# A change to a kernel

A Trainium2 kernel in raw Bass. Each change is traced through the code before it is run; then its result is given, and at the end why.

## The inputs

From the reference program:

~~~python
kernel_name = 'mk_macaron_d1_jaxref_r8_6ac093'
~~~

The reference program's inputs, by name, type and shape:

~~~text
L0_attn_x: float32 [1, 2048, 256]
L0_attn_ln1_w: float32 [256]
L0_attn_ln1_b: float32 [256]
L0_attn_ln2_w: float32 [256]
L0_attn_ln2_b: float32 [256]
L0_attn_time_decay: float32 [256]
L0_attn_time_first: float32 [256]
L0_attn_tmk: float32 [256]
L0_attn_tmv: float32 [256]
L0_attn_tmr: float32 [256]
L0_attn_Wk: float32 [256, 256]
L0_attn_Wv: float32 [256, 256]
L0_attn_Wr: float32 [256, 256]
L0_attn_Wo: float32 [256, 256]
L0_attn_cmk: float32 [256]
L0_attn_cmr: float32 [256]
L0_attn_Wck: float32 [1024, 256]
L0_attn_Wcv: float32 [256, 1024]
L0_attn_Wcr: float32 [256, 256]
L0_ffn_lut: float32 [16]
L0_ffn_gate_idx: int32 [688, 256]
L0_ffn_up_idx: int32 [688, 256]
L0_ffn_down_idx: int32 [256, 688]
~~~

## The kernel

This version passes the check below. Parts that the changes do not touch are left out, as marked.

~~~python
from contextlib import ExitStack
import concourse.bass as bass
from concourse import mybir
P = 128
F32 = mybir.dt.float32
F32R = mybir.dt.float32r
I32 = mybir.dt.int32
ALU = mybir.AluOpType
ACT = mybir.ActivationFunctionType
T, C, I, H = 2048, 256, 688, 1024
EPS = 1e-5
NEG_INF = -1e38
CT = 256
NC = T // CT
TT = CT // P
KC = C // P
W = TT * C
IP = 3
KI = 2 * IP
ILAST = I - (KI - 1) * P
IFULL = (KI - 1) * P
UPROW = 64
assert ILAST <= UPROW and UPROW + ILAST <= P
KH = H // P
HP = KH // 2
HID = KH + 2
LUT = 16
PARAMS = ["ln1_w", "ln1_b", "ln2_w", "ln2_b", "time_decay", "time_first", "tmk", "tmv", "tmr", "cmk", "cmr"]
SQUARE = ["Wk", "Wv", "Wr", "Wo", "Wcr"]
LOOP0, LOOP1 = 4, NC
def need(eng, sem, value):
    if isinstance(value, int) and value <= 0:
        return
    eng.wait_ge(sem, value)
def upto(per, index, count):
    if isinstance(count, int) and count <= 0:
        return 0
    return per * (count - 1) + index + 1
def build(nc, x, params, lut, idx_gate, idx_up, idx_down, square, wck, wcv, out):
    with ExitStack() as ctx:
        def sb(name, shape, dt=F32):
            return ctx.enter_context(nc.sbuf_tensor(name, [P, *shape], dt))
        def sem(name):
            return ctx.enter_context(nc.semaphore(name))
        gu = [[ctx.enter_context(nc.psum_tensor(f"gu{i}{j}", [P, 2, CT], F32)) for j in range(2)] for i in range(2)]
        bankA = ctx.enter_context(nc.psum_tensor("bankA", [P, 2, CT], F32))
        bankB = ctx.enter_context(nc.psum_tensor("bankB", [P, 2, CT], F32))
        bankC = ctx.enter_context(nc.psum_tensor("bankC", [P, 2, CT], F32))
        bankT = ctx.enter_context(nc.psum_tensor("bankT", [P, 2, CT], F32))
# ... lines 50 to 68 left out
        hval = sb("hval", [2, W])
        hid = [sb(f"hid{s}", [HID, CT], F32R) for s in ("_hi", "_lo")]
        x1 = sb("x1", [TT, C])
        EARLY = len(SQUARE) * W + KC * H + KH * C + W
        with nc.sbuf_tensor("early", [P, EARLY], F32) as early:
# ... lines 74 to 86 left out
        DECODE = 2 * KC * I + KI * C + 2 * 8 * W
        region = sb("region", [DECODE])
        at = [0]
        def take(*shape):
            n = 1
            for s in shape:
                n *= s
            v = region[:, at[0]:at[0] + n]
            at[0] += n
            if len(shape) == 2:
                v = v.rearrange("p (a b) -> p a b", a=shape[0])
            if len(shape) == 3:
                v = v.rearrange("p (a b c) -> p a b c", a=shape[0], b=shape[1])
            return v
# ... lines 101 to 130 left out
        l_par, l_lut, l_dn, l_raw = (sem(f"l_{n}") for n in ("par", "lut", "dn", "raw"))
        l_idx = [sem(f"l_idx{p}") for p in range(IP)]
        s_x, s_out = sem("s_x"), sem("s_out")
        g_ident, g_clear, g_leaf, g_wlo, g_raw = (sem(f"g_{n}") for n in ("ident", "clear", "leaf", "wlo", "raw"))
# ... lines 135 to 137 left out
        g_ve, g_pw, g_rs = [[sem(f"g_{n}{k}") for k in range(4)] for n in ("ve", "pw", "rs")]
        g_mr = [sem(f"g_mr{k}") for k in range(4)]
        g_y, g_x12, g_x1k = sem("g_y"), sem("g_x12"), sem("g_x1k")
        a_z = [sem(f"a_z{k}") for k in range(4)]
        a_zh = {k: sem(f"a_zh{k}") for k in (0, 3)}
        v_zl = {k: sem(f"v_zl{k}") for k in (0, 3)}
        p_t = [sem(f"p_t{k}") for k in range(4)]
        p_gu, a_sil, v_h, a_hh, g_hl = ([sem(f"{n}{s}") for s in "AC"] for n in ("p_gu", "a_sil", "v_h", "a_hh", "g_hl"))
        p_dn = [sem(f"p_dn{s}") for s in "AC"]
        v_hl = [sem(f"v_hl{s}") for s in "AC"]
        v_x1, v_out = sem("v_x1"), sem("v_out")
        a_cy1, a_xn1, v_dx1 = sem("a_cy1"), sem("a_xn1"), sem("v_dx1")
        v_xm, a_xmh, v_xml = sem("v_xm"), sem("a_xmh"), sem("v_xml")
        p_k, p_v, p_r = sem("p_k"), sem("p_v"), sem("p_r")
        v_cyw, v_pp, v_ng, a_er, a_re, a_ex = (sem(n) for n in ("v_cyw", "v_pp", "v_ng", "a_er", "a_re", "a_ex"))
        v_m, v_ab, v_n1, v_n2, g_d1, v_n, g_dn, v_de, v_rc, v_at, v_atl = (
            sem(n) for n in ("v_m", "v_ab", "v_n1", "v_n2", "g_d1", "v_n", "g_dn", "v_de", "v_rc", "v_at", "v_atl"))
        a_ath = sem("a_ath")
        p_wo, v_x2 = sem("p_wo"), sem("v_x2")
        a_cy2, a_xn2, v_dx2 = sem("a_cy2"), sem("a_xn2"), sem("v_dx2")
        v_cm, a_cmh, v_cml = sem("v_cm"), sem("a_cmh"), sem("v_cml")
        p_cr, a_th = sem("p_cr"), sem("a_th")
        p_ck, a_rl, v_h2, a_h2h, g_h2l = (sem(n) for n in ("p_ck", "a_rl", "v_h2", "a_h2h", "g_h2l"))
        p_cv, v_t3, v_x3 = sem("p_cv"), sem("v_t3"), sem("v_x3")
        def pcol(name, k):
            return par[:, PARAMS.index(name), k:k + 1]
        def flat(t):
            return t[:].rearrange("p a b -> p (a b)") if len(t.shape) == 3 else t
        def ck_bank(p):
            return gu[BANKS[TILES.index(("M", p))]][p % 2]
        TILES = [("M", 0), ("M", 1), ("M", 2), ("M", 3), ("A", 0), ("A", 1), ("A", 2), ("C", 0), ("C", 1), ("C", 2)]
        BANKS = [0, 0, 1, 1, 0, 1, 0, 1, 0, 1]
        SLOTS = [i % 2 for i in range(len(TILES))]
        PLACES = [1, 2, 3, 4, 0, 1, 2, 3, 4, 0]
        LAG = {"A": 0, "M": 2, "C": 2}
        def hid_at(stage, k):
            return 2 * PLACES[TILES.index((stage, k // 2))] + k % 2
        def hid_pair(tile):
            q = 2 * PLACES[TILES.index(tile)]
            return slice(q, q + 2)
        def last_user(slot_of, tile, it):
            i = TILES.index(tile)
            for back, js in ((0, range(i - 1, -1, -1)), (1, range(len(TILES) - 1, -1, -1))):
                for j in js:
                    c = it - back - LAG[TILES[j][0]]
                    there = 0 <= c < NC if isinstance(c, int) else True
                    if slot_of[j] == slot_of[i] and there:
                        return TILES[j], c
            return None
        def product_of(stage, p, count):
            return {"A": v_h[0], "C": v_h[1], "M": v_h2}[stage], upto(HP if stage == "M" else IP, p, count)
        DVE_LO = {"A": (0,), "C": (0, 2), "M": ()}
        def lo_of(stage, p, count):
            pairs = HP if stage == "M" else IP
            mine = DVE_LO[stage] if p in DVE_LO[stage] else [q for q in range(pairs) if q not in DVE_LO[stage]]
            done = {"A": (v_hl[0], g_hl[0]), "C": (v_hl[1], g_hl[1]), "M": (None, g_h2l)}[stage][0 if p in DVE_LO[stage] else 1]
            return done, upto(len(mine), list(mine).index(p), count)
        def wait_slot(eng, slot_of, tile, it, done):
            before = last_user(slot_of, tile, it)
            if before is not None:
                (stage, p), c = before
                need(eng, *done(stage, p, c + 1))
        slices = []
        for p in range(IP):
            c0, c1 = p * 2 * P, min((p + 1) * 2 * P, I)
            whole = [(w_gate[i][:, :, c0:c1], 0, c1 - c0) for i in range(2)]
# ... lines 204 to 208 left out
            slices.append((idx_gu[:, 1, :, c0:c1], parts, c1 - c0, l_idx[p]))
        for p in range(IP):
            parts = [[(w_down[i][:, 2 * p:2 * p + 2, :], 0, C) for i in range(2)]]
            slices.append((idx_dn[:, 2 * p:2 * p + 2, :], parts, C, l_dn))
        NSL = len(slices)
        ACT_LEAVES = 4
# ... lines 215 to 217 left out
        NRAW, NSQ = len(raws), len(SQUARE)
        BETWEEN = {4: 0, 6: 1, 8: 2}
        def two(t, cols, c0=0, c1=None):
            return t[:, 0:2 * cols].rearrange("p (k c) -> p k c", k=2)[:, :, c0:c1]
        block = ctx.enter_context(nc.Block())
        @block.sync
        def _(sp):
            sp.dma_start(lutb[:], lut).then_inc(l_lut, 16)
            def load_x(a):
                need(sp, v_x1, a)
                sp.dma_start(x_in[:], x[bass.ds(a * CT, CT), :].rearrange("(t p) c -> p t c", p=P)).then_inc(s_x, 16)
            for p in range(IP):
                c0, c1 = p * 2 * P, min((p + 1) * 2 * P, I)
                for m, idx in enumerate((idx_gate, idx_up)):
# ... lines 232 to 244 left out
            def store(d):
                sp.wait_ge(v_out, d + 1)
                sp.dma_start(out[bass.ds(d * CT, CT), :].rearrange("(t p) c -> p t c", p=P), out_sb).then_inc(s_out, 16)
# ... lines 248 to 257 left out
        def _(pe):
            def product(parts, lo_waits, terms):
                for half in range(2):
                    if half == 1:
                        for s, v in lo_waits:
                            pe.wait_ge(s, v)
                    for n, (o, weight, acts, stationary) in enumerate(terms):
                        for w, x in (((0, 0), (1, 0)) if half == 0 else ((0, 1),)):
                            l, m = (weight[w], acts[x]) if stationary == "weight" else (acts[x], weight[w])
                            first = half == 0 and n == 0 and w == 0 and parts[0]
                            last = half == 1 and n == len(terms) - 1 and parts[1]
                            mm = pe.matmul(o, l, m, start=first, stop=last, skip_group_check=True)
                return mm
            def feat(bank, weight, cols, acts):
                return [(bank[:, i, :], [u[:, k, c0:c0 + P] for u in weight], [h[:, k, :] for h in acts], "weight")
                        for i, c0 in enumerate(cols) for k in range(KC)]
            def tok(bank, weight, acts, tiles, rows=P):
                return [(bank[:, t, :], [u[0:rows, kw, :] for u in weight],
                         [h[0:rows, ka, t * P:(t + 1) * P] for h in acts], "acts")
                        for kw, ka in tiles for t in range(TT)]
            def transposes(k, c, src, free_sem, free_count):
                pe.wait_ge(a_z[k], c + 1)
                need(pe, free_sem, free_count)
                for t in range(TT):
                    for f in range(KC):
                        mm = pe.transpose(bankT[:, f, t * P:(t + 1) * P], src[:, t, f * P:(f + 1) * P], ident[:])
                mm.then_inc(p_t[k], 1)
            def time_mix(b, j):
                bank, done, free_sem, count = (
                    (bankA, p_k, a_th, b),
                    (bankB, p_v, v_x1, b + 1),
                    (bankC, p_r, v_out, b - 1))[j]
                pe.wait_ge(a_xmh, upto(3, j, b + 1))
                need(pe, free_sem, count)
                product((True, True), [(v_xml, upto(3, j, b + 1))],
                        feat(bank, [w[:, j] for w in w_sq], (0, P), [h[:, j] for h in mix])).then_inc(done, 1)
            def cv(c, free_sem, count):
                pe.wait_ge(free_sem, count)
                for g in range(HP):
                    pe.wait_ge(a_h2h, upto(HP, g, c + 1))
                    mm = product((g == 0, g == HP - 1), [(g_h2l, upto(HP, g, c + 1))],
                                 tok(bankA, w_cv, hid, [(k, hid_at("M", k)) for k in (2 * g, 2 * g + 1)]))
                mm.then_inc(p_cv, 1)
            def gate_up(tile, c, it):
                s, p = "AC".index(tile[0]), tile[1]
                bank, z = gu[BANKS[TILES.index(tile)]], (z0, z3)[s]
                wait_slot(pe, BANKS, tile, it, product_of)
                lo_waits = [(v_zl[(0, 3)[s]], c + 1)] if p == 0 else []
                cols = (2 * p * P, (2 * p + 1) * P)
                if p < IP - 1:
                    product((True, True), lo_waits, feat(bank[0], w_gate, cols, z))
                    mm = product((True, True), [], feat(bank[1], w_up, cols, z))
                else:
                    product((True, False), lo_waits, feat(bank[0], w_gate, cols[:1], z))
                    packed = [(bank[0][0:UPROW + ILAST, 1, :], [u[:, k, IFULL:] for u in w_gate], [h[:, k, :] for h in z],
                               "weight") for k in range(KC)]
# ... lines 314 to 316 left out
            def down(s, c, bank, pairs):
                for p in pairs:
                    pe.wait_ge(a_hh[s], upto(IP, p, c + 1))
                    at = [(k, hid_at("AC"[s], k)) for k in (2 * p, 2 * p + 1)]
                    terms = tok(bank, w_down, hid, at) if p < IP - 1 else (
                        tok(bank, w_down, hid, at[:1]) + tok(bank, w_down, hid, at[1:], ILAST))
                    mm = product((p == 0, p == IP - 1), [lo_of("AC"[s], p, c + 1)], terms)
                if pairs[-1] == IP - 1:
                    mm.then_inc(p_dn[s], 1)
            def att_out(b, free_sem, count):
                pe.wait_ge(a_ath, b + 1)
                pe.wait_ge(free_sem, count)
                product((True, True), [(v_atl, b + 1)], tok(bankA, [w[:, 3] for w in w_sq], att, [(k, k) for k in range(KC)])
                        ).then_inc(p_wo, 1)
            def cr(c):
                pe.wait_ge(a_cmh, upto(2, 0, c + 1))
                pe.wait_ge(v_x2, c + 1)
                product((True, True), [(v_cml, upto(2, 0, c + 1))],
                        tok(bankA, [w[:, 4] for w in w_sq], [h[:, 0] for h in cmix], [(k, k) for k in range(KC)])
                        ).then_inc(p_cr, 1)
            def ck(c, g, it):
                if g == 0:
                    pe.wait_ge(a_cmh, upto(2, 1, c + 1))
                if g % 2 == 0:
                    wait_slot(pe, BANKS, ("M", g), it, product_of)
                product((True, True), [(v_cml, upto(2, 1, c + 1))] if g == 0 else [],
                        feat(ck_bank(g), w_ck, (2 * g * P, (2 * g + 1) * P), [h[:, 1] for h in cmix])).then_inc(p_ck, 1)
            def iteration(it, A, B, C_, D):
                a, b, c, d = it, it - 1, it - 2, it - 3
                if D:
                    pe.wait_ge(a_er, c + 1 if C_ else NC)
                    down(1, d, bankC, (0, 1))
                if D:
# ... lines 350 to 384 left out
                if A:
                    if B:
                        pe.wait_ge(v_n2, b + 1)
                    else:
                        pe.wait_ge(a_whi, NSL - 1)
                        pe.wait_ge(g_wlo, NSL - 1)
                    down(0, a, bankB, (0,))
                if C_:
                    transposes(3, c, z03_tok, *((v_zl[0], a + 1) if A else (a_xn1, NC) if B else (a_xn2, NC)))
                if A:
                    down(0, a, bankB, (1,))
# ... lines 396 to 398 left out
                if A:
                    if A and not B:
                        pe.wait_ge(a_whi, NSL)
                        pe.wait_ge(g_wlo, NSL)
                    down(0, a, bankB, (2,))
                if B:
                    att_out(b, *((v_t3, c + 1) if C_ else (v_ng, b + 1)))
                if C_:
                    gate_up(("C", 1), c, it)
                    gate_up(("C", 2), c, it)
                if B:
                    transposes(2, b, z12_tok, *((v_zl[3], c + 1) if C_ else (v_zl[0], a + 1)))
            pe.wait_ge(g_ident, 2)
            iteration(0, True, False, False, False)
# ... lines 413 to 421 left out
        def _(act):
            def split_hi(dst, src):
                return act.copy(dst, src)
            def decode(before, after):
                def leaves_of(n):
                    cols = slices[n][2]
                    act.wait_ge(v_bit, n + 1)
                    need(act, g_wlo, n - 1)
                    for j in range(ACT_LEAVES):
                        ins = act.activation(leaves[n % 2][:, j, 0:2 * cols], bit0[n % 2][:, 0:2 * cols], ACT.Identity,
                                             bias=lutb[:, 2 * j:2 * j + 1], scale=lutd[:, j:j + 1])
                    ins.then_inc(a_leaf, 1)
                def hi_of(n):
                    _, parts, cols, _ = slices[n]
                    act.wait_ge(v_sel, 3 * (n + 1))
                    for (hi, c0, c1), _ in parts:
                        ins = split_hi(hi, two(leaves[n % 2][:, 0], cols, c0, c1))
                    ins.then_inc(a_whi, 1)
# ... lines 440 to 443 left out
                for n in range(NSL):
                    hi_of(n)
                    if n in BETWEEN:
                        hidden_hi(("A", BETWEEN[n]), 0, [])
                    if n + 1 in BETWEEN:
                        silu(("A", BETWEEN[n + 1]), 0, 0)
                    if n + 2 < NSL:
                        leaves_of(n + 2)
            def split_raws():
                act.wait_ge(l_raw, 16 * NRAW)
                for raw, hi, _ in raws:
                    split_hi(hi, raw).then_inc(a_raw, 1)
            def normalise(k, c, dst, src, free):
                act.wait_ge(g_rs[k], c + 1)
                for s, v in free:
                    need(act, s, v)
                scale, shift = (rstd[:, k], nbias[:, k]) if k != 1 else (scale2[:, 1], shift2[:, 1])
                for t in range(TT):
                    ins = act.activation(dst[:, t, :], src[:, t, :], ACT.Identity, bias=shift[:, t:t + 1],
                                         scale=scale[:, t:t + 1])
                ins.then_inc(a_z[k], 1)
            def affine(k, c, xn, cy, done, wn, bn, free):
                for s, v in free:
                    need(act, s, v)
                act.copy(xn[:, :, 0:1], xn[:, :, CT:CT + 1]).then_inc(cy, 1)
                act.wait_ge(p_t[k], c + 1)
                act.wait_ge(cy, c + 1)
                for f in range(KC):
                    ins = act.activation(xn[:, f, 1:CT + 1], bankT[:, f, :], ACT.Identity, bias=pcol(bn, f), scale=pcol(wn, f))
                ins.then_inc(done, 1)
            def iteration(it, A, B, C_, D):
                a, b, c, d = it, it - 1, it - 2, it - 3
                if C_:
                    affine(2, c, xn2, a_cy2, a_xn2, "ln2_w", "ln2_b", [(v_cm, upto(2, 1, c))])
                if D:
                    hidden_hi(("C", 2), d, [(p_dn[0], b + 1 if B else NC)])
                if B:
                    normalise(1, b, z12_tok, x1, [(p_t[2], c + 1)])
                if C_:
                    mix_hi(cmix, c, 0, 2, v_cm, a_cmh, p_cr, c)
                if C_:
                    mix_hi(cmix, c, 1, 2, v_cm, a_cmh, p_ck, HP * c)
                if B:
                    affine(1, b, xn1, a_cy1, a_xn1, "ln1_w", "ln1_b", [(v_xm, upto(3, 2, b))])
                if A:
                    normalise(0, a, z03_tok, x_in, [(p_t[3], d + 1)])
                if C_:
                    act.wait_ge(p_cr, c + 1)
                    need(act, v_x3, c)
                    act.activation(th, bankA[:], ACT.Tanh, scale=0.5).then_inc(a_th, 1)
                if C_:
                    relu(c, 0, it)
                if B:
                    mix_hi(mix, b, 0, 3, v_xm, a_xmh, p_k, b)
                free = [(p_dn[0], b + 1 if B else NC), (p_dn[1], d + 1)]
                if C_:
                    relu(c, 1, it)
                    hidden_hi(("M", 0), c, free)
                if A:
                    act.wait_ge(p_t[0], a + 1)
                    need(act, p_gu[0], upto(IP, IP - 1, a))
                    split_hi(z0[0][:], bankT[:]).then_inc(a_zh[0], 1)
                if B:
                    mix_hi(mix, b, 1, 3, v_xm, a_xmh, p_v, b)
                if C_:
                    relu(c, 2, it)
                    hidden_hi(("M", 1), c, free)
                if B:
                    mix_hi(mix, b, 2, 3, v_xm, a_xmh, p_r, b)
                if C_:
                    relu(c, 3, it)
                    hidden_hi(("M", 2), c, free)
                    hidden_hi(("M", 3), c, free)
                if B:
                    act.activation(warm[:], mhalf[:], ACT.Exp)
                    act.wait_ge(v_ng, b + 1)
                    need(act, g_dn, b)
                    act.activation(ex[:, 0], ng, ACT.Relu, scale=-1.0)
                    act.activation(ex[:, 1], ng, ACT.Relu).then_inc(a_re, 1)
                    act.wait_ge(a_re, 2 * b + 1)
                    act.activation(ex[:, 0:2], ex[:, 0:2], ACT.Exp, scale=-1.0).then_inc(a_ex, 1)
                    for f in range(KC):
                        act.activation(ex[:, 2, f], ng[:, f], ACT.Relu, bias=upw[:, f:f + 1], scale=-1.0)
                        ins = act.activation(ex[:, 3, f], ng[:, f], ACT.Relu, bias=nupw[:, f:f + 1])
                    ins.then_inc(a_re, 1)
                    act.wait_ge(a_re, 2 * b + 2)
                    act.activation(ex[:, 2:4], ex[:, 2:4], ACT.Exp, scale=-1.0).then_inc(a_ex, 1)
                    act.wait_ge(p_r, b + 1)
                    need(act, v_de, b)
                    act.activation(flat(er), flat(bankC), ACT.Exp, scale=-1.0).then_inc(a_er, 1)
                free = [(p_cv, c + 1)] if C_ else [(p_dn[0], a)]
                if A:
                    silu(("A", 0), a, it)
                    hidden_hi(("A", 0), a, [(p_dn[1], d + 1)])
                    silu(("A", 1), a, it)
                if C_:
                    normalise(3, c, z03_tok, x3, [(p_t[0], a + 1) if A else (p_t[3], c)])
                if A:
                    hidden_hi(("A", 1), a, free)
                    silu(("A", 2), a, it)
                if C_:
                    act.wait_ge(p_t[3], c + 1)
                    need(act, p_gu[1], upto(IP, IP - 1, c))
                    split_hi(z3[0][:], bankT[:]).then_inc(a_zh[3], 1)
                if A:
                    hidden_hi(("A", 2), a, free)
                if B:
                    act.wait_ge(v_at, b + 1)
                    need(act, p_wo, b)
                    split_hi(att[0][:], n1).then_inc(a_ath, 1)
                if C_:
                    silu(("C", 0), c, it)
                    hidden_hi(("C", 0), c, free)
                    silu(("C", 1), c, it)
                if B:
                    normalise(2, b, z12_tok, x2, [(p_t[1], b + 1)])
                if C_:
                    hidden_hi(("C", 1), c, free)
                    silu(("C", 2), c, it)
            def mix_hi(operand, c, j, per, ready, done, free_sem, count):
                act.wait_ge(ready, upto(per, j, c + 1))
                need(act, free_sem, count)
                split_hi(operand[0][:, j], xm3(j % 2)).then_inc(done, 1)
            def silu(tile, c, it):
                s, i = "AC".index(tile[0]), TILES.index(tile)
                act.wait_ge(p_gu[s], upto(IP, tile[1], c + 1))
                wait_slot(act, SLOTS, tile, it, product_of)
                gate = gu[BANKS[i]][0]
                if tile[1] < IP - 1:
                    act.activation(sil[:, SLOTS[i]], flat(gate), ACT.Silu).then_inc(a_sil[s], 1)
                else:
                    act.activation(sil[:, SLOTS[i], 0:CT], gate[:, 0, :], ACT.Silu)
                    act.activation(sil[0:ILAST, SLOTS[i], CT:], gate[0:ILAST, 1, :], ACT.Silu).then_inc(a_sil[s], 1)
            def relu(c, g, it):
                act.wait_ge(p_ck, upto(HP, g, c + 1))
                wait_slot(act, SLOTS, ("M", g), it, product_of)
                act.activation(sil[:, SLOTS[TILES.index(("M", g))]], flat(ck_bank(g)), ACT.Relu).then_inc(a_rl, 1)
            def hidden_hi(tile, c, free):
                stage, p = tile
                per, ready, done = {"A": (IP, v_h[0], a_hh[0]), "C": (IP, v_h[1], a_hh[1]), "M": (HP, v_h2, a_h2h)}[stage]
                act.wait_ge(ready, upto(per, p, c + 1))
                for fs, fv in free:
                    need(act, fs, fv)
                whole = hval[:, SLOTS[TILES.index(tile)]].rearrange("p (a b) -> p a b", a=2)
                split_hi(hid[0][:, hid_pair(tile)], whole).then_inc(done, 1)
            def xm3(j):
                return xm[:, j].rearrange("p (a b) -> p a b", a=2)
            act.wait_ge(l_par, 16)
            act.activation(wdec[:], par[:, PARAMS.index("time_decay"), :], ACT.Exp).then_inc(a_dec, 1)
            act.wait_ge(l_lut, 16)
            act.wait_ge(v_lutd, 1)
            def before():
                normalise(0, 0, z03_tok, x_in, [])
            def after():
                act.wait_ge(p_t[0], 1)
                split_hi(z0[0][:], bankT[:]).then_inc(a_zh[0], 1)
# ... lines 600 to 612 left out
        def _(dve):
            def lo(dst, whole, hi):
                return dve.tensor_tensor(dst, whole, hi.bitcast(F32), ALU.subtract)
            def prologue():
                dve.wait_ge(l_lut, 16)
                dve.tensor_tensor(lutd[:], lutb[:, 1:LUT:2], lutb[:, 0:LUT:2], ALU.subtract).then_inc(v_lutd, 1)
                dve.wait_ge(g_ident, 2)
            def constants():
                dve.wait_ge(a_dec, 1)
                dve.tensor_scalar(wdec[:], wdec[:], -1.0, None, ALU.mult).then_inc(v_init, 1)
                dve.wait_ge(v_init, 1)
                dve.tensor_tensor(upw[:], wdec[:], par[:, PARAMS.index("time_first"), :], ALU.add).then_inc(v_init, 1)
                dve.wait_ge(v_init, 2)
                dve.tensor_scalar(nupw[:], upw[:], -1.0, None, ALU.mult).then_inc(v_init, 1)
            def decode(before, after):
                def bit(n):
                    idx, _, cols, loaded = slices[n]
                    dve.wait_ge(loaded, 32)
                    need(dve, a_leaf, n - 1)
                    need(dve, g_leaf, n - 1)
                    dve.tensor_scalar(two(bit0[n % 2], cols), idx, 1, None, ALU.bitwise_and).then_inc(v_bit, 1)
                bit(0)
                before()
                for n in range(NSL):
                    idx, _, cols, _ = slices[n]
                    need(dve, v_sel, 3 * n)
                    for lev in range(3):
                        dve.tensor_scalar(two(mask[lev], cols), idx, 2 << lev, None, ALU.bitwise_and).then_inc(v_mask, 1)
                    if n + 1 < NSL:
                        bit(n + 1)
# ... lines 643 to 647 left out
                        need(dve, v_sel, 3 * n + lev)
                        st = 1 << lev
                        dve.copy_predicated(tree[:, 0:8:2 * st, 0:2 * cols],
                                            mask[lev][:, 0:2 * cols].unsqueeze(1).to_broadcast([P, 4 >> lev, 2 * cols]),
                                            tree[:, st:8:2 * st, 0:2 * cols]).then_inc(v_sel, 1)
                    if n == 0:
                        after()
                    if n in BETWEEN:
                        product(("A", BETWEEN[n]), 0, 0)
                    if n - 1 in BETWEEN and BETWEEN[n - 1] in DVE_LO["A"]:
                        hidden_lo(("A", BETWEEN[n - 1]), 0)
            def split_squares(n0, n1):
                for n in range(n0, n1):
                    raw, hi, lo_ = raws[n]
                    dve.wait_ge(a_raw, n + 1)
                    lo(lo_, raw, hi).then_inc(v_raw, 1)
            def residual(a):
                dve.wait_ge(p_dn[0], a + 1)
                need(dve, g_x1k, a)
                need(dve, a_z[1], a)
                dve.scalar_tensor_tensor(x1[:], bankB[:], 0.5, x_in[:], ALU.mult, ALU.add).then_inc(v_x1, 1)
            def clear():
                dve.wait_ge(a_whi, NSL)
                dve.wait_ge(g_wlo, NSL)
                dve.memset(xn1[:, :, CT:CT + 1], 0.0)
                dve.memset(xn2[:, :, CT:CT + 1], 0.0)
                dve.memset(state[:, 0, :, CT:CT + 1], NEG_INF)
                dve.memset(state[:, 1:3, :, CT:CT + 1], 0.0).then_inc(v_clear, 1)
                dve.wait_ge(v_clear, 1)
            def stats(k, c, src):
                for t in range(TT):
                    ins = dve.bn_stats(st6[:, k, t, :], src[:, t, :])
                ins.then_inc(v_st[k], 1)
                dve.wait_ge(g_ident, 2)
                dve.wait_ge(v_st[k], c + 1)
                need(dve, g_rs[k], c)
                for t in range(TT):
                    ins = dve.bn_aggr(mv[:, k, t, :], st6[:, k, t, :])
                ins.then_inc(v_mv[k], 1)
            def product(tile, c, it):
                s, i = "AC".index(tile[0]), TILES.index(tile)
                dve.wait_ge(a_sil[s], upto(IP, tile[1], c + 1))
                wait_slot(dve, SLOTS, tile, it, lo_of)
                gate, up = gu[BANKS[i]]
                h, g = hval[:, SLOTS[i]], sil[:, SLOTS[i]]
                if tile[1] < IP - 1:
                    dve.tensor_tensor(h, g, flat(up), ALU.mult).then_inc(v_h[s], 1)
                else:
                    dve.tensor_tensor(h[:, 0:CT], g[:, 0:CT], up[:, 0, :], ALU.mult)
                    dve.tensor_tensor(h[0:ILAST, CT:], g[0:ILAST, CT:], gate[UPROW:UPROW + ILAST, 1, :], ALU.mult
                                      ).then_inc(v_h[s], 1)
            def relu_square(c, g, it):
                q = SLOTS[TILES.index(("M", g))]
                dve.wait_ge(a_rl, upto(HP, g, c + 1))
                wait_slot(dve, SLOTS, ("M", g), it, lo_of)
                dve.tensor_tensor(hval[:, q], sil[:, q], flat(ck_bank(g)), ALU.mult).then_inc(v_h2, 1)
            def wkv_state(b):
                dve.tensor_copy(state[:, :, :, 0:1], state[:, :, :, CT:CT + 1]).then_inc(v_cyw, 1)
                dve.wait_ge(v_cyw, b + 1)
                dve.wait_ge(p_k, b + 1)
                for f in range(KC):
                    ins = dve.tensor_tensor_scan(state[:, 0, f, 1:CT + 1], wdec[:, f:f + 1].to_broadcast([P, CT]), bankA[:, f, :],
                                                 state[:, 0, f, 0:1], ALU.add, ALU.max)
                ins.then_inc(v_pp, 1)
                dve.wait_ge(v_pp, b + 1)
                need(dve, a_re, 2 * b)
                for f in range(KC):
                    ins = dve.scalar_tensor_tensor(ng[:, f], state[:, 0, f, 0:CT], wdec[:, f:f + 1], bankA[:, f, :],
                                                   ALU.add, ALU.subtract)
                ins.then_inc(v_ng, 1)
            def wkv_scans(b):
                dve.wait_ge(a_ex, 2 * b + 1)
                dve.wait_ge(p_v, b + 1)
                need(dve, v_at, b)
                dve.tensor_tensor(kv_m, ex[:, 1], bankB[:], ALU.mult).then_inc(v_m, 1)
                dve.wait_ge(v_m, b + 1)
                for f in range(KC):
                    for j, add in ((1, kv_m[:, f]), (2, ex[:, 1, f])):
                        ins = dve.tensor_tensor_scan(state[:, j, f, 1:CT + 1], ex[:, 0, f], add, state[:, j, f, 0:1],
                                                     ALU.mult, ALU.add)
                ins.then_inc(v_ab, 1)
            def wkv_new(b):
                dve.wait_ge(a_ex, 2 * b + 2)
                need(dve, v_atl, b)
                need(dve, a_ath, b)
                dve.tensor_tensor(n2, ex[:, 3], bankB[:], ALU.mult).then_inc(v_n2, 1)
            def wkv_sums(b):
                dve.wait_ge(v_ab, b + 1)
                dve.tensor_tensor(n1, ex[:, 2], state[:, 1, :, 0:CT], ALU.mult).then_inc(v_n1, 1)
                dve.wait_ge(v_n1, b + 1)
                dve.tensor_tensor(n1, n1, n2, ALU.add).then_inc(v_n, 1)
            def wkv_sigmoid(b):
                dve.wait_ge(v_n, b + 1)
                dve.wait_ge(g_dn, b + 1)
                dve.wait_ge(a_er, b + 1)
                dve.scalar_tensor_tensor(n2, er, 1.0, kv_m, ALU.add, ALU.mult).then_inc(v_de, 1)
            def wkv_reciprocal(b, f):
                dve.wait_ge(v_de, b + 1)
                dve.reciprocal(kv_m[:, f], n2[:, f]).then_inc(v_rc, 1)
            def wkv_ratio(b):
                dve.wait_ge(v_rc, KC * (b + 1))
                dve.tensor_tensor(n1, n1, kv_m, ALU.mult).then_inc(v_at, 1)
            def mix_whole(src, j, name, free, done):
                for s, v in free:
                    need(dve, s, v)
                for f in range(KC):
                    ins = dve.scalar_tensor_tensor(xm[:, j % 2, f * CT:(f + 1) * CT], dx[:, f], pcol(name, f),
                                                   src[:, f, 0:CT], ALU.mult, ALU.add)
                ins.then_inc(done, 1)
            def mix_lo(operand, c, j, per, whole, hi, done):
                dve.wait_ge(whole, upto(per, j, c + 1))
                dve.wait_ge(hi, upto(per, j, c + 1))
                lo(operand[1][:, j], xm[:, j % 2].rearrange("p (a b) -> p a b", a=2), operand[0][:, j]).then_inc(done, 1)
            def hidden_lo(tile, c):
                stage, p = tile
                s = "AC".index(stage)
                dve.wait_ge(a_hh[s], upto(IP, p, c + 1))
                lo(hid[1][:, hid_pair(tile)], hval[:, SLOTS[TILES.index(tile)]].rearrange("p (a b) -> p a b", a=2),
                   hid[0][:, hid_pair(tile)]).then_inc(v_hl[s], 1)
            def cmix_whole(c, j):
                n = upto(3, 2 - j, c + 1)
                mix_whole(xn2, j, ("cmr", "cmk")[j], [(v_xml, n), (a_xmh, n)], v_cm)
            def tmix_whole(b, j):
                if j < 2:
                    free = [(v_cml, upto(2, j, b)), (a_cmh, upto(2, j, b))]
                else:
                    free = [(v_xml, upto(3, 0, b + 1)), (a_xmh, upto(3, 0, b + 1))]
                mix_whole(xn1, j, ("tmk", "tmv", "tmr")[j], free, v_xm)
            def iteration(it, A, B, C_, D):
# ... lines 777 to 779 left out
                    stats(0, a, x_in)
                if D:
                    product(("C", 2), d, it - 1)
                if C_:
                    dve.wait_ge(a_xn2, c + 1)
                    need(dve, v_xm, upto(3, 2, c + 1))
                    dve.tensor_tensor(dx, xn2[:, :, 1:CT + 1], xn2[:, :, 0:CT], ALU.subtract).then_inc(v_dx2, 1)
                    dve.wait_ge(v_dx2, c + 1)
                    if D:
                        hidden_lo(("C", 2), d)
                    cmix_whole(c, 0)
                    cmix_whole(c, 1)
                    mix_lo(cmix, c, 0, 2, v_cm, a_cmh, v_cml)
                    mix_lo(cmix, c, 1, 2, v_cm, a_cmh, v_cml)
                if D and not C_:
                    hidden_lo(("C", 2), d)
                if D:
                    dve.wait_ge(p_dn[1], d + 1)
                    need(dve, s_out, 16 * d)
                    dve.scalar_tensor_tensor(out_sb, bankC[:], 0.5, x3, ALU.mult, ALU.add).then_inc(v_out, 1)
                if B:
                    dve.wait_ge(a_xn1, b + 1)
                    need(dve, v_cm, upto(2, 1, b))
                    dve.tensor_tensor(dx, xn1[:, :, 1:CT + 1], xn1[:, :, 0:CT], ALU.subtract).then_inc(v_dx1, 1)
                    dve.wait_ge(v_dx1, b + 1)
# ... lines 805 to 817 left out
                    tmix_whole(b, 2)
                if C_:
                    relu_square(c, 2, it)
                if B:
                    mix_lo(mix, b, 2, 3, v_xm, a_xmh, v_xml)
                if C_:
                    relu_square(c, 3, it)
                if B:
                    wkv_state(b)
                    wkv_scans(b)
                    wkv_new(b)
                if C_:
                    dve.wait_ge(p_cv, c + 1)
                    dve.scalar_tensor_tensor(th, th, 1.0, bankA[:], ALU.add, ALU.mult).then_inc(v_t3, 1)
                    dve.wait_ge(v_t3, c + 1)
                    dve.wait_ge(g_x12, c + 1)
                    need(dve, v_out, d + 1)
                    dve.scalar_tensor_tensor(x3, th, 0.5, x12, ALU.mult, ALU.add).then_inc(v_x3, 1)
                if A:
                    product(("A", 0), a, it)
                if C_:
                    dve.wait_ge(v_x3, c + 1)
                    stats(3, c, x3)
                if A:
                    hidden_lo(("A", 0), a)
                    product(("A", 1), a, it)
                if B:
                    wkv_sums(b)
                    wkv_sigmoid(b)
                if B:
                    wkv_reciprocal(b, 0)
                if A:
                    product(("A", 2), a, it)
                if C_:
                    dve.wait_ge(a_zh[3], c + 1)
                    lo(z3[1][:], bankT[:], z3[0][:]).then_inc(v_zl[3], 1)
                if B:
                    wkv_reciprocal(b, 1)
                    wkv_ratio(b)
                    dve.wait_ge(a_ath, b + 1)
                    lo(att[1][:], n1, att[0][:]).then_inc(v_atl, 1)
                if C_:
                    product(("C", 0), c, it)
                if A:
                    residual(a)
                if B:
                    dve.wait_ge(p_wo, b + 1)
                    dve.wait_ge(g_y, b + 1)
                    need(dve, g_x12, c + 1)
                    dve.tensor_tensor(x2, bankA[:], y, ALU.add).then_inc(v_x2, 1)
                    dve.wait_ge(v_x2, b + 1)
                    stats(2, b, x2)
                if C_:
                    hidden_lo(("C", 0), c)
                if A:
                    dve.wait_ge(v_x1, a + 1)
                    stats(1, a, x1)
                if C_:
                    product(("C", 1), c, it)
            prologue()
            constants()
            def before():
                dve.wait_ge(s_x, 16)
                stats(0, 0, x_in)
            def after():
                dve.wait_ge(a_zh[0], 1)
                lo(z0[1][:], bankT[:], z0[0][:]).then_inc(v_zl[0], 1)
# ... lines 885 to 900 left out
        def _(pool):
            def rsqrt(k, c):
                pool.wait_ge(v_mv[k], c + 1)
                need(pool, a_z[k], c)
                pool.tensor_tensor(veps[:, k], mv[:, k, :, 1], eps[:], ALU.add).then_inc(g_ve[k], 1)
                pool.tensor_tensor(nmean[:, k], mv[:, k, :, 0], minus[:], ALU.mult).then_inc(g_mr[k], 1)
                pool.wait_ge(g_ve[k], c + 1)
                pool.tensor_tensor(rstd[:, k], veps[:, k], mhalf[:], ALU.pow).then_inc(g_pw[k], 1)
                pool.wait_ge(g_pw[k], c + 1)
                pool.wait_ge(g_mr[k], c + 1)
                pool.tensor_tensor(nbias[:, k], nmean[:, k], rstd[:, k], ALU.mult).then_inc(g_rs[k], 1)
            def rsqrt_double(c):
# ... lines 913 to 926 left out
                pool.tensor_tensor(shift2[:], scale2[:], nmean[:, 1:2].to_broadcast([P, 2, TT]), ALU.mult).then_inc(g_rs[1], 1)
            def hidden_lo(tile, c):
                stage, p = tile
                ready, per = {"A": (a_hh[0], IP), "C": (a_hh[1], IP), "M": (a_h2h, HP)}[stage]
                pool.wait_ge(ready, upto(per, p, c + 1))
                whole = hval[:, SLOTS[TILES.index(tile)]].rearrange("p (a b) -> p a b", a=2)
                pool.tensor_tensor(hid[1][:, hid_pair(tile)], whole, hid[0][:, hid_pair(tile)].bitcast(F32),
                                   ALU.subtract).then_inc(lo_of(stage, p, 1)[0], 1)
            def decode():
                def leaves_of(n):
                    cols = slices[n][2]
                    pool.wait_ge(v_bit, n + 1)
                    need(pool, a_whi, n - 1)
                    for j in range(ACT_LEAVES, 8):
                        ins = pool.tensor_scalar(leaves[n % 2][:, j, 0:2 * cols], bit0[n % 2][:, 0:2 * cols],
                                                 lutd[:, j:j + 1], lutb[:, 2 * j:2 * j + 1], ALU.mult, ALU.add)
                    ins.then_inc(g_leaf, 1)
                leaves_of(0)
                rsqrt(0, 0)
                leaves_of(1)
                for n in range(NSL):
                    _, parts, cols, _ = slices[n]
                    pool.wait_ge(a_whi, n + 1)
                    for (hi, c0, c1), (lo_, _, _) in parts:
                        ins = pool.tensor_tensor(lo_, two(leaves[n % 2][:, 0], cols, c0, c1), hi.bitcast(F32), ALU.subtract)
                    ins.then_inc(g_wlo, 1)
                    if n + 2 < NSL:
                        leaves_of(n + 2)
                    if n in BETWEEN and BETWEEN[n] not in DVE_LO["A"]:
                        hidden_lo(("A", BETWEEN[n]), 0)
            def split_rest():
                for n, (raw, hi, lo_) in enumerate(raws[NSQ:]):
                    pool.wait_ge(a_raw, NSQ + n + 1)
                    pool.tensor_tensor(lo_, raw, hi.bitcast(F32), ALU.subtract).then_inc(g_raw, 1)
            def iteration(it, A, B, C_, D):
                a, b, c, d = it, it - 1, it - 2, it - 3
                if A:
                    rsqrt(0, a)
                if C_:
                    for g in range(HP):
                        hidden_lo(("M", g), c)
                if C_:
                    pool.wait_ge(v_x2, c + 1)
                    need(pool, v_x3, c)
                    pool.tensor_tensor(x12, x2, x1k, ALU.add).then_inc(g_x12, 1)
                if B:
                    before = c + 1 if isinstance(it, int) else pool.snap(c + 1)
                    pool.wait_ge(g_ident, 2)
                    need(pool, g_x12, before)
                    pool.tensor_scalar(x1k, x1[:], 1.0, 0.0, ALU.mult, ALU.add).then_inc(g_x1k, 1)
                    pool.wait_ge(g_ident, 2)
                    need(pool, v_x2, before)
                    for t in range(TT):
                        ins = pool.tensor_scalar(y[:, t], x1[:, t], scale2[:, 0, t:t + 1], shift2[:, 0, t:t + 1],
                                                 ALU.mult, ALU.add)
                    ins.then_inc(g_y, 1)
                    if B and not C_:
                        split_rest()
                    pool.wait_ge(v_ab, b + 1)
                    pool.wait_ge(a_ex, 2 * b + 2)
                    pool.tensor_tensor(kv_m, ex[:, 2], state[:, 2, :, 0:CT], ALU.mult).then_inc(g_d1, 1)
                    pool.wait_ge(g_d1, b + 1)
                    pool.tensor_tensor(kv_m, kv_m, ex[:, 3], ALU.add).then_inc(g_dn, 1)
                if C_:
                    rsqrt(3, c)
                if A:
                    hidden_lo(("A", 1), a)
                if A:
                    hidden_lo(("A", 2), a)
                if B:
                    rsqrt(2, b)
                if A:
                    rsqrt_double(a)
                if C_:
                    hidden_lo(("C", 1), c)
            idx_last = idx_dn[:, KI - 1, :]
            pool.memset(idx_last, 0).then_inc(g_clear, 1)
            for const, value in ((mhalf, -0.5), (eps, EPS), (minus, -1.0)):
                pool.memset(const[:], value)
# ... lines 1006 to 1025 left out
def kernel(**inputs):
# ... lines 1027 to 1029 left out
    def tiles(w):
        r, c = w.shape
        return np.ascontiguousarray(w.reshape(r // P, P, c).transpose(1, 0, 2))
    def get(name):
        return np.asarray(inputs["L0_" + name])
# ... lines 1035 to 1047 left out
    args = [nc.dram_tensor(n, a.shape, mybir.dt.from_np(a.dtype), kind="ExternalInput").ap() for n, a in arrays.items()]
    out = nc.dram_tensor("out", (T, C), F32, kind="ExternalOutput").ap()
# ... lines 1050 to 1053 left out
~~~

## The check

Each version is built for the chip and then run in the instruction-level simulator with its race detector on. The run must end, and the outputs must be finite and agree with the reference within bounds. A version can fail by a data race, a semaphore race, a deadlock, NaN or inf, wrong values, a read of memory that it has not written, or a refusal by the build. The simulator fills memory that was never written with NaN and refuses most reads of bytes that still belong to an earlier tile.

## Change 1, to the kernel above

~~~diff
--- before.py
+++ after.py
@@ -144,7 +144,7 @@
         p_t = [sem(f"p_t{k}") for k in range(4)]
         p_gu, a_sil, v_h, a_hh, g_hl = ([sem(f"{n}{s}") for s in "AC"] for n in ("p_gu", "a_sil", "v_h", "a_hh", "g_hl"))
         p_dn = [sem(f"p_dn{s}") for s in "AC"]
-        v_hl = [sem(f"v_hl{s}") for s in "AC"]
+        v_hlC = sem("v_hlC")
         v_x1, v_out = sem("v_x1"), sem("v_out")
         a_cy1, a_xn1, v_dx1 = sem("a_cy1"), sem("a_xn1"), sem("v_dx1")
         v_xm, a_xmh, v_xml = sem("v_xm"), sem("a_xmh"), sem("v_xml")
@@ -186,11 +186,11 @@
             return None
         def product_of(stage, p, count):
             return {"A": v_h[0], "C": v_h[1], "M": v_h2}[stage], upto(HP if stage == "M" else IP, p, count)
-        DVE_LO = {"A": (0,), "C": (0, 2), "M": ()}
+        DVE_LO = {"A": (), "C": (2,), "M": ()}
         def lo_of(stage, p, count):
             pairs = HP if stage == "M" else IP
             mine = DVE_LO[stage] if p in DVE_LO[stage] else [q for q in range(pairs) if q not in DVE_LO[stage]]
-            done = {"A": (v_hl[0], g_hl[0]), "C": (v_hl[1], g_hl[1]), "M": (None, g_h2l)}[stage][0 if p in DVE_LO[stage] else 1]
+            done = {"A": (None, g_hl[0]), "C": (v_hlC, g_hl[1]), "M": (None, g_h2l)}[stage][0 if p in DVE_LO[stage] else 1]
             return done, upto(len(mine), list(mine).index(p), count)
         def wait_slot(eng, slot_of, tile, it, done):
             before = last_user(slot_of, tile, it)
@@ -514,6 +514,8 @@
                     relu(c, 3, it)
                     hidden_hi(("M", 2), c, free)
                     hidden_hi(("M", 3), c, free)
+                if A:
+                    silu(("A", 0), a, it)
                 if B:
                     act.activation(warm[:], mhalf[:], ACT.Exp)
                     act.wait_ge(v_ng, b + 1)
@@ -522,6 +524,8 @@
                     act.activation(ex[:, 1], ng, ACT.Relu).then_inc(a_re, 1)
                     act.wait_ge(a_re, 2 * b + 1)
                     act.activation(ex[:, 0:2], ex[:, 0:2], ACT.Exp, scale=-1.0).then_inc(a_ex, 1)
+                    if A:
+                        hidden_hi(("A", 0), a, [(p_dn[1], d + 1)])
                     for f in range(KC):
                         act.activation(ex[:, 2, f], ng[:, f], ACT.Relu, bias=upw[:, f:f + 1], scale=-1.0)
                         ins = act.activation(ex[:, 3, f], ng[:, f], ACT.Relu, bias=nupw[:, f:f + 1])
@@ -533,8 +537,8 @@
                     act.activation(flat(er), flat(bankC), ACT.Exp, scale=-1.0).then_inc(a_er, 1)
                 free = [(p_cv, c + 1)] if C_ else [(p_dn[0], a)]
                 if A:
-                    silu(("A", 0), a, it)
-                    hidden_hi(("A", 0), a, [(p_dn[1], d + 1)])
+                    if not B:
+                        hidden_hi(("A", 0), a, [(p_dn[1], d + 1)])
                     silu(("A", 1), a, it)
                 if C_:
                     normalise(3, c, z03_tok, x3, [(p_t[0], a + 1) if A else (p_t[3], c)])
@@ -654,8 +658,6 @@
                         after()
                     if n in BETWEEN:
                         product(("A", BETWEEN[n]), 0, 0)
-                    if n - 1 in BETWEEN and BETWEEN[n - 1] in DVE_LO["A"]:
-                        hidden_lo(("A", BETWEEN[n - 1]), 0)
             def split_squares(n0, n1):
                 for n in range(n0, n1):
                     raw, hi, lo_ = raws[n]
@@ -731,9 +733,9 @@
                 need(dve, v_atl, b)
                 need(dve, a_ath, b)
                 dve.tensor_tensor(n2, ex[:, 3], bankB[:], ALU.mult).then_inc(v_n2, 1)
-            def wkv_sums(b):
                 dve.wait_ge(v_ab, b + 1)
                 dve.tensor_tensor(n1, ex[:, 2], state[:, 1, :, 0:CT], ALU.mult).then_inc(v_n1, 1)
+            def wkv_sum(b):
                 dve.wait_ge(v_n1, b + 1)
                 dve.tensor_tensor(n1, n1, n2, ALU.add).then_inc(v_n, 1)
             def wkv_sigmoid(b):
@@ -758,12 +760,11 @@
                 dve.wait_ge(whole, upto(per, j, c + 1))
                 dve.wait_ge(hi, upto(per, j, c + 1))
                 lo(operand[1][:, j], xm[:, j % 2].rearrange("p (a b) -> p a b", a=2), operand[0][:, j]).then_inc(done, 1)
-            def hidden_lo(tile, c):
-                stage, p = tile
-                s = "AC".index(stage)
-                dve.wait_ge(a_hh[s], upto(IP, p, c + 1))
+            def last_lo(d):
+                dve.wait_ge(a_hh[1], upto(IP, IP - 1, d + 1))
+                tile = ("C", IP - 1)
                 lo(hid[1][:, hid_pair(tile)], hval[:, SLOTS[TILES.index(tile)]].rearrange("p (a b) -> p a b", a=2),
-                   hid[0][:, hid_pair(tile)]).then_inc(v_hl[s], 1)
+                   hid[0][:, hid_pair(tile)]).then_inc(v_hlC, 1)
             def cmix_whole(c, j):
                 n = upto(3, 2 - j, c + 1)
                 mix_whole(xn2, j, ("cmr", "cmk")[j], [(v_xml, n), (a_xmh, n)], v_cm)
@@ -786,13 +787,13 @@
                     dve.tensor_tensor(dx, xn2[:, :, 1:CT + 1], xn2[:, :, 0:CT], ALU.subtract).then_inc(v_dx2, 1)
                     dve.wait_ge(v_dx2, c + 1)
                     if D:
-                        hidden_lo(("C", 2), d)
+                        last_lo(d)
                     cmix_whole(c, 0)
                     cmix_whole(c, 1)
                     mix_lo(cmix, c, 0, 2, v_cm, a_cmh, v_cml)
                     mix_lo(cmix, c, 1, 2, v_cm, a_cmh, v_cml)
                 if D and not C_:
-                    hidden_lo(("C", 2), d)
+                    last_lo(d)
                 if D:
                     dve.wait_ge(p_dn[1], d + 1)
                     need(dve, s_out, 16 * d)
@@ -824,6 +825,9 @@
                     relu_square(c, 3, it)
                 if B:
                     wkv_state(b)
+                if A:
+                    product(("A", 0), a, it)
+                if B:
                     wkv_scans(b)
                     wkv_new(b)
                 if C_:
@@ -833,16 +837,12 @@
                     dve.wait_ge(g_x12, c + 1)
                     need(dve, v_out, d + 1)
                     dve.scalar_tensor_tensor(x3, th, 0.5, x12, ALU.mult, ALU.add).then_inc(v_x3, 1)
-                if A:
-                    product(("A", 0), a, it)
                 if C_:
                     dve.wait_ge(v_x3, c + 1)
                     stats(3, c, x3)
-                if A:
-                    hidden_lo(("A", 0), a)
                     product(("A", 1), a, it)
                 if B:
-                    wkv_sums(b)
+                    wkv_sum(b)
                     wkv_sigmoid(b)
                 if B:
                     wkv_reciprocal(b, 0)
@@ -867,8 +867,6 @@
                     dve.tensor_tensor(x2, bankA[:], y, ALU.add).then_inc(v_x2, 1)
                     dve.wait_ge(v_x2, b + 1)
                     stats(2, b, x2)
-                if C_:
-                    hidden_lo(("C", 0), c)
                 if A:
                     dve.wait_ge(v_x1, a + 1)
                     stats(1, a, x1)
@@ -982,6 +980,8 @@
                     ins.then_inc(g_y, 1)
                     if B and not C_:
                         split_rest()
+                    if A:
+                        hidden_lo(("A", 0), a)
                     pool.wait_ge(v_ab, b + 1)
                     pool.wait_ge(a_ex, 2 * b + 2)
                     pool.tensor_tensor(kv_m, ex[:, 2], state[:, 2, :, 0:CT], ALU.mult).then_inc(g_d1, 1)
@@ -993,6 +993,8 @@
                     hidden_lo(("A", 1), a)
                 if A:
                     hidden_lo(("A", 2), a)
+                if C_:
+                    hidden_lo(("C", 0), c)
                 if B:
                     rsqrt(2, b)
                 if A:
~~~

### Trace

1. The hunks, in order.
 - Semaphores: `v_hl` (two) becomes `v_hlC` (one).
 - `DVE_LO` becomes `{"A": (), "C": (2,), "M": ()}`; `lo_of` names `v_hlC` and `g_hl`.
 - ACT iteration: `silu(("A", 0))` moves ahead of the exponentials. `hidden_hi(("A", 0))` moves after the first `a_ex`, or stays behind `if not B`.
 - DVE decode: its `hidden_lo` is removed.
 - DVE `wkv_new` takes in the `n1` product; `wkv_sums` becomes `wkv_sum`.
 - DVE `hidden_lo` becomes `last_lo`, used for ("C", 2) only.
 - DVE iteration: `product(("A", 0))` moves between `wkv_state` and `wkv_scans`. The lines around `stats(3, ...)` change, with `product(("A", 1))` left after them. `hidden_lo` of A0 and C0 go.
 - Pool iteration: gains `hidden_lo(("A", 0))` and `hidden_lo(("C", 0))`.

2. Semaphore counts in `lo_of`. For A, `mine` is [0, 1, 2], so tile A0 of chunk 0 is g_hl[0] = 1, A1 is 2, A2 is 3; chunk 1 gives 4, 5, 6. For C, tiles 0 and 1 are `mine` = [0, 1], so chunk 0 gives g_hl[1] = 1, 2; C2 gives v_hlC = 1. Pool's increment goes to `lo_of(stage, p, 1)[0]`, which is g_hl for all of these, and `last_lo` increments v_hlC once per chunk. Pool's order in an iteration is A0, A1, A2 and C0, C1. The numbering agrees.

3. Decode. Is the low part of A0 still written in chunk 0? Pool's line is `if n in BETWEEN and BETWEEN[n] not in DVE_LO["A"]`. With an empty tuple it now takes n = 4 too (A0), besides 6 and 8 if NSL reaches them; the lines that fill out `slices` are partly left out. At n = 4 Pool waits for a_hh[0] >= 1, which ACT's `hidden_hi(("A", 0), 0, [])` gives at its own n = 4, after DVE's `product` at n = 4. Before this, Pool's `leaves_of(6)` waits for v_bit >= 7, given by DVE's bit(6) at n = 5, which does not depend on Pool's low part. No cycle shows here.

4. ACT, iteration 1 (A and B true, C_ and D false; a = 1, b = 0, c = -1, d = -2). These flags follow from `a, b, c, d = it, it - 1, it - 2, it - 3`; the calls after `iteration(0, True, False, False, False)` are left out, but chunk 2's predecessor stage has no valid c before it = 2, and the text itself has the branch `if B and not C_`. `silu(("A", 0), 1, 1)` waits p_gu[0] >= upto(3, 0, 2) = 4. Its slot is SLOTS[4] = 0; `last_user` skips M2 and M0 (c = -1), skips C1 (c = -2), and finds A2 at chunk 0, so v_h[0] >= 3. That is met by the decode products. a_sil[0] reaches 4.

5. DVE, iteration 1: `wkv_state(0)`, then `product(("A", 0), 1, 1)`. It waits a_sil[0] >= 4 and, through `lo_of`, g_hl[0] >= 3, which closes the hval slot 0 against Pool's read of A2. v_h[0] becomes 4. ACT's silu A0 does not wait for this product, and the `v_ng` it later needs was issued by DVE before the product. No cycle.

6. ACT continues: Relus, `a_ex` = 1, then `hidden_hi(("A", 0), 1, ...)` waits v_h[0] >= 4, met; a_hh[0] = 4. DVE's `wkv_scans` waits a_ex >= 1, met earlier. DVE `wkv_new(0)` waits a_ex >= 2, given after that. Pool's `hidden_lo(("A", 0), 1)` waits a_hh[0] >= 4 and gives g_hl[0] = 4 before its own wait on v_ab >= 1. v_ab comes from `wkv_scans`, which needs nothing from Pool. This part flows.

7. The moved `n1` product. Are its inputs ready? ex[:, 2] comes with a_ex >= 2b + 2, waited for at the head of `wkv_new`; the state comes with v_ab >= b + 1, waited for right before. The old readers of n1 are ACT's split (`a_ath`) and DVE's own att low part (`v_atl`), both waited for at the head. `wkv_sum` then waits v_n1. These need v_n1 and v_n to be counted once per chunk, which they are.

8. Who issues `product(("A", 1), 1, 1)`? The result of the hunk reads:
 `if C_:` / `dve.wait_ge(v_x3, c + 1)` / `stats(3, c, x3)` / `product(("A", 1), a, it)`.
 The removed `if A:` was the guard of that product. The remaining line has the same indentation, so it belongs to `if C_:`. In iteration 1, C_ is false, so DVE never issues the product of A1 there.

9. Does anything depend on it? DVE goes on to `wkv_sum(0)`, `wkv_sigmoid(0)`, `wkv_reciprocal(0, 0)`, and `product(("A", 2), 1, 1)`, which waits a_sil[0] >= upto(3, 2, 2) = 6. ACT: `silu(("A", 1))` brings a_sil[0] to 5. Then `hidden_hi(("A", 1), 1, free)` waits v_h[0] >= upto(3, 1, 2) = 5. v_h[0] is 4: three from chunk 0, one from A0. The only next increment is the product of A2 on DVE. That product waits for a_sil[0] = 6, whose silu stands behind this `hidden_hi` on ACT. The Trainium skill page on ScalarE and VectorE queues (PSUM page) gives both as strict FIFO, so neither can pass its blocked instruction. The cycle is ACT on v_h[0] >= 5 and DVE on a_sil[0] >= 6.

10. Could an engine elsewhere raise either semaphore? a_sil[0] is raised only in ACT's `silu`, v_h[0] only in DVE's `product`. PE's `down(0, 1, bankB, (1,))` waits a_hh[0] >= 5 and gives neither. Pool stands at `hidden_lo(("A", 1), 1)`. All stay blocked.

11. The other end: at it = 8, A is false and C_ true, so `product(("A", 1), 8, 8)` would wait a_sil[0] >= upto(3, 1, 9) = 26, while silu runs only to 24. A second stall, never reached. Middle iterations have all flags true and are right.

12. Remaining places. Pool `hidden_lo(("C", 0), c)` waits a_hh[1] and precedes C1, as its count needs. `last_lo(d)` waits a_hh[1] >= 3(d + 1), the same as before. Is there a race before the stall? Pool's write of hid[1] places 0 and 1 for chunk 1 follows a_hh[0] >= 4. The last PE readers of those places were the `down` of A0 in chunk 0. The residual's p_dn[0] wait precedes v_x1, on whose stats ACT's `normalise(1, 0, ...)` depends through g_rs[1], and ACT issues that before `hidden_hi` A0. That read is ordered. The build has no evident refusal in the printed lines: no printed use of `v_hl` or `wkv_sums` remains.

13. Weighing: the semaphore renumbering, the moved n1 product and Pool's low parts close. The lost `if A:` makes a two-engine cycle in iteration 1, on every schedule and before any output is complete. The forecast is a deadlock.

Verdict before the run: it deadlocks (chance of passing: 2 in 100).

### Result

The version deadlocked.

~~~text
DeadlockException: Deadlock detected!
simulate(): machine quiescent with 45 timeline(s) still parked — deadlock:
  core 0 I-2522: parked on SemWait { wait: SyncWait { sync_type: semaphore, id: 168, ant_name: Some("v_hA"), wait_mode: sem_ge_imm, wait_value: Some(5), wait_reg: None }, receive_overhead_ns: 4 }
  core 0 I-3469: parked on SemWait { wait: SyncWait { sync_type: semaphore, id: 166, ant_name: Some("a_silA"), wait_mode: sem_ge_imm, wait_value: Some(6), wait_reg: None }, receive_overhead_ns: 11 }
  core 0 I-388: parked on SemWait { wait: SyncWait { sync_type: semaphore, id: 170, ant_name: Some("a_hhA"), wait_mode: sem_ge_imm, wait_value: Some(5), wait_reg: None }, receive_overhead_ns: 29 }
~~~

## Trying a fix

Steps 8 and 9 found this fault: ACT waits v_hA at 5, DVE waits a_silA at 6, and PE's a_hhA at 5 is the wait of step 10. The repair must give `product(("A", 1), a, it)` its own `if A:` again, which also cures step 11.

~~~diff
--- before.py
+++ after.py
@@ -841,4 +841,5 @@
                     dve.wait_ge(v_x3, c + 1)
                     stats(3, c, x3)
+                if A:
                     product(("A", 1), a, it)
                 if B:
~~~

DVE now issues the A1 product in iteration 1, so v_hA reaches 5, ACT passes to the A2 silu and a_silA reaches 6. Iteration 8 no longer asks for a product of A. The middle iterations keep their order. The remaining risk is a fault hidden so far: an alias of n1, now written earlier, or a PE order in the left-out lines that conflicts with the earlier A0 silu. The printed counts agree, so a pass is likely. Chance of passing: 88 in 100.

The patched version passed the check.

The run confirms the restored guard: the check ends with right values (the patched version was not run on a chip). The patch cures the fault and gives up no part of the change; no other printed line needs the same repair. No run tested the other hunks alone. The try's "PE's a_hhA at 5" is not shown: the message names no engine, and Pool's `hidden_lo(("A", 1), 1)` waits for the same count.

## Why change 1 failed

A wait for at least a count needs that many increments issued, so a product must be issued for every chunk whose silu is issued, and DVE must reach it without first needing a wait that depends on it. The rule comes from the code's counts and from the Trainium skill's PSUM page, which gives the ScalarE and VectorE queues as strict FIFO. Before the change, `if A:` above `hidden_lo(("A", 0), a)` also covered `product(("A", 1), a, it)`. A chip would hang as well, since nothing else printed raises either semaphore (not run).

The trace in hindsight. The forecast was right. Step 8 decided it, by reading the remaining indentation, and step 9 gave both waits as the message prints them. The result also agrees with step 10: a third wait, on `a_hhA`, is parked, though the message does not name its engine. Step 11's second stall (26 against 24 at it = 8) recounts correctly but no run reached it; the patched version does not have it, because `if A:` skips the product there. Step 3 rested partly on the left-out lines that fill `slices`, and step 4's flags on left-out calls of `iteration`; the parked waits and the passing run fit both.

To carry over. When a change deletes a stage guard, or statements under one, in a software-pipelined kernel, read which guard the remaining statements now stand under. Then count their semaphores in the iterations where the two flags differ, at the start and at the end.
